# A change to a kernel

A Trainium2 kernel in raw Bass. Each change is traced through the code before it is run; then its result is given, and at the end why.

## The inputs

From the reference program:

~~~python
kernel_name = 'mk_dlrm_tower_d1_rec_r8_2623c5'
~~~

The reference program's inputs, by name, type and shape:

~~~text
dense_ctx: float32 [512, 16]
ids: int32 [512, 40]
tbl_0: float32 [125000, 64]
tbl_1: float32 [12500, 64]
tbl_2: float32 [1000, 64]
tbl_3: float32 [1000, 64]
tbl_4: float32 [1000, 64]
tbl_5: float32 [125000, 64]
tbl_6: float32 [1250, 64]
tbl_7: float32 [12500, 64]
tbl_8: float32 [1250, 64]
tbl_9: float32 [12500, 64]
tbl_10: float32 [12500, 64]
tbl_11: float32 [125000, 64]
tbl_12: float32 [1000, 64]
tbl_13: float32 [12500, 64]
tbl_14: float32 [1250, 64]
tbl_15: float32 [12500, 64]
tbl_16: float32 [1250, 64]
tbl_17: float32 [1000, 64]
tbl_18: float32 [1250, 64]
tbl_19: float32 [1250, 64]
tbl_20: float32 [1250, 64]
tbl_21: float32 [1250, 64]
tbl_22: float32 [1250, 64]
tbl_23: float32 [1250, 64]
tbl_24: float32 [1000, 64]
tbl_25: float32 [1250, 64]
tbl_26: float32 [12500, 64]
tbl_27: float32 [1000, 64]
tbl_28: float32 [1000, 64]
tbl_29: float32 [1000, 64]
tbl_30: float32 [1250, 64]
tbl_31: float32 [1250, 64]
tbl_32: float32 [1000, 64]
tbl_33: float32 [1000, 64]
tbl_34: float32 [1000, 64]
tbl_35: float32 [1000, 64]
tbl_36: float32 [1000, 64]
tbl_37: float32 [1000, 64]
tbl_38: float32 [1250, 64]
tbl_39: float32 [1250, 64]
W_top1: float32 [796, 512]
b_top1: float32 [512]
W_top2: float32 [512, 256]
b_top2: float32 [256]
W_top3: float32 [256, 1]
L0_rec_W: float32 [780, 64, 64]
~~~

## The kernel

This version passes the check below.

~~~python
from contextlib import ExitStack
import concourse.bass as bass
from concourse import mybir
F32 = mybir.dt.float32
I32 = mybir.dt.int32
ALU = mybir.AluOpType
ACT = mybir.ActivationFunctionType
ROWS = 128
BANK = 512
FIELDS = 40
DIM = 64
BATCH = 512
DENSE = 16
CHUNKS = BATCH // ROWS
UNITS = FIELDS // 2
QUAD = 32
ROUND = 4
DUO_SLOTS = 3
PROD_ROUNDS = 4
PROD_SLOTS = PROD_ROUNDS * ROUND
LAG = 2
GATHER_SLOTS = 4
W_SLOTS = 8
PAIRED = 12
QUADS = (UNITS - PAIRED) // 2
BLOCK_ROUNDS = QUAD // 4
DENSE_AT = 104
GATHERS_A_ROUND = 2
def pair_index(i, j):
    return i * FIELDS - i * (i + 1) // 2 + (j - i - 1)
HOT_FIELDS = [2, 3, 4, 12]
HOT_UNITS = len(HOT_FIELDS) // 2
LANES = 125
HOT_SLOTS = 3
FIELD_ORDER = HOT_FIELDS + [f for f in range(FIELDS) if f not in HOT_FIELDS]
def fields_of(u):
    return FIELD_ORDER[2 * u], FIELD_ORDER[2 * u + 1]
class Plan:
    def __init__(self):
        pairs = []
        for u in range(PAIRED):
            pairs += [("pair", k, u) for k in range(u)]
            if u % 2:
                pairs.append(("own", u - 1, u))
        assert len(pairs) % ROUND == 0
        self.rounds = [pairs[i:i + ROUND] for i in range(0, len(pairs), ROUND)]
        self.quad_start = []
        inside = []
        for c in range(QUADS):
            u = PAIRED + 2 * c
            self.quad_start.append(len(self.rounds))
            inside += [("pair", u, u + 1), ("own", u, u + 1)]
            if len(inside) == ROUND:
                self.rounds.append(inside)
                inside = []
            for k in range(0, u, 2):
                self.rounds.append([("low", k, c), ("low", k + 1, c), ("high", k, c), ("high", k + 1, c)])
        assert not inside
        self.duos = [d for r in self.rounds for d in r]
        self.blocks = -(-len(self.rounds) // BLOCK_ROUNDS)
        self.tail_rows = 4 * (len(self.rounds) - BLOCK_ROUNDS * (self.blocks - 1))
        self.first_shared = self.quad_start[1] - 2
        self.added = [r for r in range(self.first_shared, len(self.rounds)) if self.is_quad(r)]
    def is_quad(self, r):
        return self.rounds[r][0][0] == "low"
    def first_round(self, u):
        if u >= PAIRED:
            return self.quad_start[(u - PAIRED) // 2]
        return next(d for d, duo in enumerate(self.duos) if u in duo[1:]) // ROUND
    def transposed_at(self, u):
        if u >= PAIRED:
            return ROUND * (self.first_round(u) - 2 + u % 2)
        return next(d for d, duo in enumerate(self.duos) if u in duo[1:])
    def tile_pairs(self, d, half):
        kind, k, c = self.duos[d]
        if kind == "own":
            a, b = fields_of(c if half else k)
            return ((b, a, slice(0, DIM)), None) if half else (None, (a, b, slice(0, DIM)))
        i = fields_of(k)[half]
        if kind == "pair":
            return tuple((i, j, slice(0, DIM)) for j in fields_of(c))
        part = slice(0, DIM // 2) if kind == "low" else slice(DIM // 2, DIM)
        u = PAIRED + 2 * c
        return tuple((i, j, part) for j in fields_of(u) + fields_of(u + 1))
    def place(self, d, half):
        r, n = divmod(d, ROUND)
        row = 4 * (r % BLOCK_ROUNDS)
        if not self.is_quad(r):
            row += 2 * (n // 2)
        return r // BLOCK_ROUNDS, 2 * (n % 2) + half, row
def dlrm_tower(nc, ids, hot_ids, lane_rows, tables, w1_in, w2_in, head_in, dense_in, w_in, identity, selector, out):
    plan = Plan()
    NBLK = plan.blocks
    H1 = w1_in.shape[2]
    H2 = w2_in.shape[2]
    M1, M2 = H1 // ROWS, H2 // ROWS
    TAIL_K = DENSE_AT + DENSE
    with ExitStack() as ctx:
        def sb(name, shape, dt=F32):
            return ctx.enter_context(nc.sbuf_tensor(name, shape, dt))
        def psum(name, shape):
            return ctx.enter_context(nc.psum_tensor(name, shape, F32))
        def sem(name):
            return ctx.enter_context(nc.semaphore(name))
        ids_sb = sb("ids_sb", [ROWS, CHUNKS, FIELDS], I32)
        ident = sb("ident", [ROWS, ROWS])
        select = sb("select", [ROWS, 2, 2 * QUAD])
        per_lane = lane_rows.shape[1]
        hot_ids_sb = sb("hot_ids_sb", [LANES, HOT_UNITS, 2, BATCH], I32)
        lane_rows_sb = sb("lane_rows_sb", [LANES, per_lane])
        hot_tables = sb("hot_tables", [LANES, HOT_UNITS, 2, per_lane * DIM])
        hot = sb("hot", [LANES, HOT_SLOTS, 2, BATCH])
        gathered = sb("gathered", [ROWS, GATHER_SLOTS, CHUNKS, 2 * DIM])
        x = sb("x", [ROWS, UNITS, BATCH])
        x_quad = sb("x_quad", [ROWS, 2 * QUADS, BATCH])
        w = sb("w", [ROWS, W_SLOTS, ROUND, ROWS])
        prod = sb("prod", [ROWS, PROD_SLOTS, 2, BATCH])
        zT = sb("zT", [ROWS, NBLK, BATCH])
        w1 = sb("w1", [ROWS, NBLK, H1])
        w2 = sb("w2", [ROWS, M1, H2])
        head = sb("head", [ROWS, M1 + 2 * M2])
        y_row = sb("y_row", [1, BATCH])
        h1 = [prod[:, m // 2, m % 2, :] for m in range(M1)]
        h2 = [prod[:, M1 // 2 + m // 2, m % 2, :] for m in range(M2)]
        b1, b2, w3 = head[:, 0:M1], head[:, M1:M1 + M2], head[:, M1 + M2:M1 + 2 * M2]
        y_ps = psum("y_ps", [ROWS, DUO_SLOTS, 2, BANK])
        z_ps = psum("z_ps", [ROWS, BANK])
        t_ps = psum("t_ps", [ROWS, BANK])
        h1_ps = [t_ps[:, :], y_ps[:, 0, 0, :], y_ps[:, 0, 1, :], y_ps[:, 1, 0, :]]
        h2_ps = [y_ps[:, 1, 1, :], y_ps[:, 2, 0, :]]
        out_ps = y_ps[0:1, 2, 1, :]
        assert M1 == len(h1_ps) and M2 == len(h2_ps)
        ids_loaded = sem("ids_loaded")
        ident_loaded = sem("ident_loaded")
        select_loaded = sem("select_loaded")
        head_loaded = sem("head_loaded")
        w1_loaded = sem("w1_loaded")
        dense_loaded = sem("dense_loaded")
        lane_rows_loaded = sem("lane_rows_loaded")
        hot_ids_loaded = [sem(f"hot_ids_loaded{u}") for u in range(HOT_UNITS)]
        hot_tables_loaded = [sem(f"hot_tables_loaded{u}") for u in range(HOT_UNITS)]
        hot_ready = sem("hot_ready")
        hot_used = sem("hot_used")
        w_loaded = [sem(f"w_loaded{s}") for s in range(W_SLOTS)]
        unit_gathered = [sem(f"unit_gathered{s}") for s in range(GATHER_SLOTS)]
        unit_transposed = sem("unit_transposed")
        x_ready = sem("x_ready")
        quad_ready = sem("quad_ready")
        y_ready = sem("y_ready")
        prod_ready = sem("prod_ready")
        added = [sem(f"added{s}") for s in range(PROD_ROUNDS)]
        summed = sem("summed")
        z_saved = sem("z_saved")
        tail_saved = sem("tail_saved")
        h1_summed = sem("h1_summed")
        h1_ready = sem("h1_ready")
        h2_summed = sem("h2_summed")
        h2_ready = sem("h2_ready")
        out_summed = sem("out_summed")
        out_ready = sem("out_ready")
        out_stored = sem("out_stored")
        block = ctx.enter_context(nc.Block())
        @block.sync
        def _(sp):
            sp.dma_start(ids_sb[:, :, :], ids).then_inc(ids_loaded, 16)
            for u in range(HOT_UNITS):
                sp.dma_start(hot_ids_sb[:, u, :, :],
                             hot_ids[u:u + 1, :, :].broadcast_to([LANES, 2, BATCH])).then_inc(hot_ids_loaded[u], 16)
            sp.dma_start(ident[:, :], identity).then_inc(ident_loaded, 16)
            for r in range(len(plan.rounds)):
                slot = r % W_SLOTS
                if r == 2:
                    sp.wait_ge(x_ready, 1)
                if r >= W_SLOTS:
                    sp.wait_ge(y_ready, ROUND * (r - W_SLOTS + 1))
                sp.dma_start(w[:, slot, :, :], w_in[:, ROUND * r:ROUND * (r + 1), :]).then_inc(w_loaded[slot], 16)
            sp.wait_ge(out_ready, 1)
            sp.dma_start(out.rearrange("b o -> o b"), y_row[:, :]).then_inc(out_stored, 16)
            sp.wait_ge(out_stored, 16)
        @block.gpsimd
        def _(pool):
            pool.wait_ge(ids_loaded, 16)
            def gather(g):
                u, part = divmod(g, 2 * CHUNKS)
                s, c = divmod(part, CHUNKS)
                f = fields_of(u)[s]
                slot = u % GATHER_SLOTS
                if part == 0 and u >= HOT_UNITS + GATHER_SLOTS:
                    pool.wait_ge(unit_transposed, u - HOT_UNITS - GATHER_SLOTS + 1)
                nc.gpsimd.indirect_dma_start(
                    gathered[:, slot, c, s * DIM:(s + 1) * DIM], None, tables[f][:, :],
                    bass.IndirectOffsetOnAxis(ap=ids_sb[:, c, f:f + 1], axis=0),
                ).then_inc(unit_gathered[slot], 16)
            gathers = 2 * CHUNKS * UNITS
            g = 2 * CHUNKS * HOT_UNITS
            while g < 2 * CHUNKS * (PAIRED + 4):
                gather(g)
                g += 1
            for r in range(plan.first_shared, len(plan.rounds)):
                for _ in range(GATHERS_A_ROUND):
                    if g < gathers:
                        gather(g)
                        g += 1
                if r in plan.added:
                    for n in range(2):
                        low = (ROUND * r + n) % PROD_SLOTS
                        high = low + 2
                        pool.wait_ge(prod_ready, ROUND * r + n + 3)
                        pool.dma_start(prod[:, low, :, :], prod[:, high, :, :],
                                       accum_op=ALU.add).then_inc(added[plan.added.index(r) % PROD_ROUNDS], 16)
        @block.scalar
        def _(act):
            act.dma_start(lane_rows_sb[:, :], lane_rows).then_inc(lane_rows_loaded, 16)
            for u in range(HOT_UNITS):
                for s, f in enumerate(fields_of(u)):
                    act.dma_start(hot_tables[:, u, s, :],
                                  tables[f].rearrange("(p q) e -> p (q e)", q=per_lane)).then_inc(
                                      hot_tables_loaded[u], 16)
            act.dma_start(select[:, :, :], selector).then_inc(select_loaded, 16)
            act.dma_start(head[:, :], head_in).then_inc(head_loaded, 16)
            act.dma_start(zT[DENSE_AT:TAIL_K, NBLK - 1, :], dense_in).then_inc(dense_loaded, 16)
            def save_x(u):
                if u < HOT_UNITS:
                    act.wait_ge(hot_used, per_lane * (u + 1))
                else:
                    act.wait_ge(unit_transposed, u - HOT_UNITS + 1)
                nc.scalar.copy(x[:, u, :], t_ps[:, :]).then_inc(x_ready, 1)
                if u >= PAIRED:
                    act.wait_ge(x_ready, u + 1)
                    for s in range(2):
                        for h in range(2):
                            n = 2 * (u % 2) + s
                            last = nc.scalar.copy(x_quad[n * QUAD:(n + 1) * QUAD, u - PAIRED - u % 2 + h, :],
                                                  x[s * DIM + h * QUAD:s * DIM + (h + 1) * QUAD, u, :])
                    last.then_inc(quad_ready, 1)
            def save_z(b):
                act.wait_ge(summed, BLOCK_ROUNDS * (b + 1))
                nc.scalar.copy(zT[:, b, :], z_ps[:, :]).then_inc(z_saved, 1)
            for r in range(len(plan.rounds)):
                for d in range(ROUND * r, ROUND * (r + 1)):
                    for u in range(UNITS):
                        if plan.transposed_at(u) == d:
                            save_x(u)
                if r == 12:
                    act.dma_start(w1[:, :, :], w1_in).then_inc(w1_loaded, 16)
                    act.dma_start(w2[:, :, :], w2_in).then_inc(w1_loaded, 16)
                if (r - LAG) % BLOCK_ROUNDS == BLOCK_ROUNDS - 1 and r >= LAG:
                    save_z((r - LAG) // BLOCK_ROUNDS)
            act.wait_ge(summed, len(plan.rounds))
            nc.scalar.copy(zT[0:3 * QUAD, NBLK - 1, :], z_ps[0:3 * QUAD, :]).then_inc(z_saved, 1)
            act.wait_ge(head_loaded, 16)
            for m in range(M1):
                act.wait_ge(h1_summed, m + 1)
                nc.scalar.activation(h1[m], h1_ps[m], ACT.Relu, bias=b1[:, m:m + 1]).then_inc(h1_ready, 1)
            for m in range(M2):
                act.wait_ge(h2_summed, m + 1)
                nc.scalar.activation(h2[m], h2_ps[m], ACT.Relu, bias=b2[:, m:m + 1]).then_inc(h2_ready, 1)
            act.wait_ge(out_summed, 1)
            nc.scalar.copy(y_row[:, :], out_ps).then_inc(out_ready, 1)
        @block.vector
        def _(dve):
            dve.wait_ge(lane_rows_loaded, 16)
            for u in range(HOT_UNITS):
                dve.wait_ge(hot_ids_loaded[u], 16)
                for q in range(per_lane):
                    n = per_lane * u + q
                    if n >= HOT_SLOTS:
                        dve.wait_ge(hot_used, n - HOT_SLOTS + 1)
                    nc.vector.tensor_scalar(hot[:, n % HOT_SLOTS, :, :], hot_ids_sb[:, u, :, :],
                                            lane_rows_sb[:, q:q + 1], None, ALU.is_equal).then_inc(hot_ready, 1)
            have = {"x": 0, "quads": 0}
            for d, (kind, k, c) in enumerate(plan.duos):
                r = d // ROUND
                if kind in ("low", "high"):
                    if c >= have["quads"]:
                        have["quads"] = c + 1
                        dve.wait_ge(quad_ready, 2 * have["quads"])
                    n = 2 * c if kind == "low" else 2 * c + 1
                    factor = x_quad[:, n:n + 1, :].broadcast_to([ROWS, 2, BATCH])
                else:
                    if c >= have["x"]:
                        have["x"] = c + 1
                        dve.wait_ge(x_ready, have["x"])
                    if kind == "own":
                        factor = x[:, k:k + 2, :]
                    else:
                        factor = x[:, c:c + 1, :].broadcast_to([ROWS, 2, BATCH])
                dve.wait_ge(y_ready, d + 1)
                if d % ROUND == 0 and r >= PROD_ROUNDS:
                    dve.wait_ge(summed, r - PROD_ROUNDS + 1)
                nc.vector.tensor_tensor(prod[:, d % PROD_SLOTS, :, :], y_ps[:, d % DUO_SLOTS, :, :], factor,
                                        ALU.mult).then_inc(prod_ready, 1)
            dve.wait_ge(summed, len(plan.rounds))
            nc.vector.tensor_copy(zT[3 * QUAD:3 * QUAD + plan.tail_rows, NBLK - 1, :],
                                  z_ps[3 * QUAD:3 * QUAD + plan.tail_rows, :]).then_inc(tail_saved, 1)
        @block.tensor
        def _(pe):
            def pick_unit(u):
                pe.wait_ge(hot_tables_loaded[u], 32)
                if u:
                    pe.wait_ge(x_ready, u)
                for q in range(per_lane):
                    n = per_lane * u + q
                    pe.wait_ge(hot_ready, n + 1)
                    for s in range(2):
                        last = nc.tensor.matmul(t_ps[s * DIM:(s + 1) * DIM, :],
                                                hot_tables[:, u, s, q * DIM:(q + 1) * DIM],
                                                hot[:, n % HOT_SLOTS, s, :], start=q == 0, stop=q == per_lane - 1)
                    last.then_inc(hot_used, 1)
            def transpose_unit(u):
                turn = (u - HOT_UNITS) // GATHER_SLOTS + 1
                pe.wait_ge(unit_gathered[u % GATHER_SLOTS], 16 * 2 * CHUNKS * turn)
                pe.wait_ge(x_ready, u)
                for c in range(CHUNKS):
                    last = nc.tensor.transpose(t_ps[:, c * ROWS:(c + 1) * ROWS],
                                               gathered[:, u % GATHER_SLOTS, c, :], ident[:, :])
                last.then_inc(unit_transposed, 1)
            have = {"x": 0}
            def interact(d):
                kind, k, c = plan.duos[d]
                r = d // ROUND
                if d % ROUND == 0:
                    pe.wait_ge(w_loaded[r % W_SLOTS], 16 * (r // W_SLOTS + 1))
                need = (c if kind == "own" else k) + 1
                if need > have["x"]:
                    pe.wait_ge(x_ready, need)
                    have["x"] = need
                if d >= DUO_SLOTS:
                    pe.wait_ge(prod_ready, d - DUO_SLOTS + 1)
                for half in range(2):
                    rows = slice(half * DIM, half * DIM + DIM)
                    u = k + half if kind == "own" else k
                    last = nc.tensor.matmul(y_ps[:, d % DUO_SLOTS, half, :], w[rows, r % W_SLOTS, d % ROUND, :],
                                            x[rows, u, :], start=True, stop=True)
                last.then_inc(y_ready, 1)
            def sum_round(r):
                b, _, row = plan.place(ROUND * r, 0)
                quad = plan.is_quad(r)
                if row == 0 and b:
                    pe.wait_ge(z_saved, b)
                closes = row == QUAD - 4 or r == len(plan.rounds) - 1
                if r in plan.added:
                    turn, slot = divmod(plan.added.index(r), PROD_ROUNDS)
                    pe.wait_ge(added[slot], 32 * (turn + 1))
                    duos = range(ROUND * r, ROUND * r + 2)
                else:
                    pe.wait_ge(prod_ready, ROUND * (r + 1))
                    duos = range(ROUND * r, ROUND * (r + 1))
                for d in duos:
                    for half in range(2):
                        _, q, row = plan.place(d, half)
                        last = nc.tensor.matmul(z_ps[q * QUAD:(q + 1) * QUAD, :],
                                                select[:, 1 if quad else 0, QUAD - row:2 * QUAD - row],
                                                prod[:, d % PROD_SLOTS, half, :],
                                                start=(r % BLOCK_ROUNDS == 0 and d < ROUND * r + 2),
                                                stop=closes and d >= duos[-1] - 1)
                last.then_inc(summed, 1)
            def layer1(m, blocks):
                for b in blocks:
                    rows = slice(0, TAIL_K if b == NBLK - 1 else ROWS)
                    last = nc.tensor.matmul(h1_ps[m], w1[rows, b, m * ROWS:(m + 1) * ROWS], zT[rows, b, :],
                                            start=(b == 0), stop=(b == NBLK - 1))
                return last
            pe.wait_ge(ident_loaded, 16)
            for r in range(len(plan.rounds)):
                for d in range(ROUND * r, ROUND * (r + 1)):
                    for u in range(UNITS):
                        if plan.transposed_at(u) == d:
                            if u < HOT_UNITS:
                                pick_unit(u)
                            else:
                                transpose_unit(u)
                    interact(d)
                if r == LAG:
                    pe.wait_ge(select_loaded, 16)
                if r >= LAG:
                    sum_round(r - LAG)
            sum_round(len(plan.rounds) - LAG)
            pe.wait_ge(w1_loaded, 32)
            pe.wait_ge(z_saved, NBLK - 1)
            layer1(0, range(NBLK - 1))
            for r in range(len(plan.rounds) - LAG + 1, len(plan.rounds)):
                sum_round(r)
            for m in range(1, M1):
                layer1(m, range(NBLK - 1))
            pe.wait_ge(dense_loaded, 16)
            pe.wait_ge(z_saved, NBLK)
            pe.wait_ge(tail_saved, 1)
            for m in range(M1):
                layer1(m, [NBLK - 1]).then_inc(h1_summed, 1)
            for m in range(M2):
                for k in range(M1):
                    if m == 0:
                        pe.wait_ge(h1_ready, k + 1)
                    last = nc.tensor.matmul(h2_ps[m], w2[:, k, m * ROWS:(m + 1) * ROWS], h1[k],
                                            start=(k == 0), stop=(k == M1 - 1))
                last.then_inc(h2_summed, 1)
            pe.wait_ge(head_loaded, 16)
            for k in range(M2):
                pe.wait_ge(h2_ready, k + 1)
                last = nc.tensor.matmul(out_ps, w3[:, k:k + 1], h2[k], start=(k == 0), stop=(k == M2 - 1))
            last.then_inc(out_summed, 1)
def kernel(**inputs):
    import numpy as np
    import concourse.bacc as bacc
    from concourse.bass_utils import run_bass_kernel_spmd
    plan = Plan()
    identity = np.eye(ROWS, dtype=np.float32)
    selector = np.zeros((ROWS, 2, 2 * QUAD), np.float32)
    for e in range(ROWS):
        selector[e, 0, QUAD + e // DIM] = 1.0
        selector[e, 1, QUAD + e // QUAD] = 1.0
    W = np.asarray(inputs["L0_rec_W"])
    w_rows = np.zeros((ROWS, len(plan.duos), ROWS), np.float32)
    W_top1 = np.asarray(inputs["W_top1"])
    w1_rows = np.zeros((ROWS, plan.blocks, W_top1.shape[1]), np.float32)
    for d in range(len(plan.duos)):
        for half in range(2):
            b, q, row = plan.place(d, half)
            for side, pair in enumerate(plan.tile_pairs(d, half)):
                if pair is None:
                    continue
                i, j, part = pair
                p = pair_index(min(i, j), max(i, j))
                n = part.stop - part.start
                w_rows[half * DIM:(half + 1) * DIM, d, side * n:(side + 1) * n] = (W[p] if i < j else W[p].T)[:, part]
                w1_rows[q * QUAD + row + side, b] = W_top1[p]
    pairs = FIELDS * (FIELDS - 1) // 2
    w1_rows[DENSE_AT:DENSE_AT + DENSE, plan.blocks - 1] = W_top1[pairs:]
    def by_rows(a):
        a = np.asarray(a)
        return a.reshape(-1, ROWS, a.shape[-1] if a.ndim > 1 else 1).transpose(1, 0, 2)
    w2_rows = by_rows(inputs["W_top2"])
    head = np.concatenate([by_rows(inputs[n])[:, :, 0] for n in ("b_top1", "b_top2", "W_top3")], axis=1)
    nc = bacc.Bacc("TRN2", target_bir_lowering=False, num_devices=1)
    arrays = {}
    def given(name, array):
        array = np.ascontiguousarray(array)
        arrays[name] = array
        return nc.dram_tensor(name, array.shape, mybir.dt.from_np(array.dtype), kind="ExternalInput").ap()
    hot_rows = inputs[f"tbl_{HOT_FIELDS[0]}"].shape[0]
    lane_rows = np.arange(hot_rows, dtype=np.float32).reshape(LANES, -1)
    hot_ids = np.asarray(inputs["ids"])[:, HOT_FIELDS].T.reshape(HOT_UNITS, 2, BATCH)
    tables = [given(f"in_tbl_{f}", inputs[f"tbl_{f}"]) for f in range(FIELDS)]
    ids = given("ids_rows", np.asarray(inputs["ids"]).reshape(CHUNKS, ROWS, FIELDS).transpose(1, 0, 2))
    out = nc.dram_tensor("out_0", (BATCH, 1), F32, kind="ExternalOutput").ap()
    dlrm_tower(nc, ids, given("hot_ids", hot_ids), given("lane_rows", lane_rows), tables, given("w1_rows", w1_rows), given("w2_rows", w2_rows), given("head_rows", head),
               given("dense_rows", np.asarray(inputs["dense_ctx"]).T), given("w_rows", w_rows),
               given("identity", identity), given("selector", selector), out)
    r = run_bass_kernel_spmd(nc, [arrays], core_ids=[0])
    return r.results[0]["out_0"]
~~~

## The check

Each version is built for the chip and then run in the instruction-level simulator with its race detector on. The run must end, and the outputs must be finite and agree with the reference within bounds. A version can fail by a data race, a semaphore race, a deadlock, NaN or inf, wrong values, a read of memory that it has not written, or a refusal by the build. The simulator fills memory that was never written with NaN and refuses most reads of bytes that still belong to an earlier tile. The race detector takes semaphore waits and drains, with what follows from them, as order. Queue order serves between TensorE's matmuls and transposes, except in the row-tile case below; on another engine it does not order a compute instruction's write after an earlier compute instruction's read, whatever the distance. It also counts as data races, when nothing orders them, two engines on one PSUM bank and 32-partition quadrant, reads included; two matmuls from different row tiles of one tiling mode into one bank and quadrant; and two Pool instructions in which different Q7 cores both read or both write the same 16 partitions, the cores being counted from each operand's start partition. A wait on an engine's compute instruction covers its earlier compute instructions. Most reads of SBUF or PSUM bytes last written under another tensor's name are refused, padding included.

## Change 1, to the kernel above

~~~diff
--- before.py
+++ after.py
@@ -16,11 +16,11 @@
 QUAD = 32
 ROUND = 4
 DUO_SLOTS = 3
-PROD_ROUNDS = 4
+PROD_ROUNDS = 5
 PROD_SLOTS = PROD_ROUNDS * ROUND
-LAG = 2
+LAG = 3
 GATHER_SLOTS = 4
-W_SLOTS = 8
+W_SLOTS = 6
 PAIRED = 12
 QUADS = (UNITS - PAIRED) // 2
 BLOCK_ROUNDS = QUAD // 4
@@ -60,7 +60,19 @@
         self.blocks = -(-len(self.rounds) // BLOCK_ROUNDS)
         self.tail_rows = 4 * (len(self.rounds) - BLOCK_ROUNDS * (self.blocks - 1))
         self.first_shared = self.quad_start[1] - 2
-        self.added = [r for r in range(self.first_shared, len(self.rounds)) if self.is_quad(r)]
+        self.added_by_pool = []
+        self.added_by_dma = []
+        shared = CHUNKS * 2 * (UNITS - PAIRED - 4) // GATHERS_A_ROUND
+        for r in range(self.first_shared, len(self.rounds) - 2):
+            if not self.is_quad(r):
+                continue
+            if r < self.first_shared + shared:
+                if r % 3:
+                    self.added_by_dma.append(r)
+            elif r % 2:
+                self.added_by_dma.append(r)
+            else:
+                self.added_by_pool.append(r)
     def is_quad(self, r):
         return self.rounds[r][0][0] == "low"
     def first_round(self, u):
@@ -109,10 +121,10 @@
         hot_ids_sb = sb("hot_ids_sb", [LANES, HOT_UNITS, 2, BATCH], I32)
         lane_rows_sb = sb("lane_rows_sb", [LANES, per_lane])
         hot_tables = sb("hot_tables", [LANES, HOT_UNITS, 2, per_lane * DIM])
-        hot = sb("hot", [LANES, HOT_SLOTS, 2, BATCH])
         gathered = sb("gathered", [ROWS, GATHER_SLOTS, CHUNKS, 2 * DIM])
         x = sb("x", [ROWS, UNITS, BATCH])
         x_quad = sb("x_quad", [ROWS, 2 * QUADS, BATCH])
+        hot = x_quad[0:LANES, 2 * (QUADS - HOT_SLOTS):2 * QUADS, :]
         w = sb("w", [ROWS, W_SLOTS, ROUND, ROWS])
         prod = sb("prod", [ROWS, PROD_SLOTS, 2, BATCH])
         zT = sb("zT", [ROWS, NBLK, BATCH])
@@ -148,7 +160,8 @@
         quad_ready = sem("quad_ready")
         y_ready = sem("y_ready")
         prod_ready = sem("prod_ready")
-        added = [sem(f"added{s}") for s in range(PROD_ROUNDS)]
+        added = sem("added")
+        dma_added = [sem(f"dma_added{s}") for s in range(PROD_ROUNDS)]
         summed = sem("summed")
         z_saved = sem("z_saved")
         tail_saved = sem("tail_saved")
@@ -201,13 +214,16 @@
                     if g < gathers:
                         gather(g)
                         g += 1
-                if r in plan.added:
-                    for n in range(2):
-                        low = (ROUND * r + n) % PROD_SLOTS
-                        high = low + 2
+                for n in range(2):
+                    low = prod[:, (ROUND * r + n) % PROD_SLOTS, :, :]
+                    high = prod[:, (ROUND * r + n) % PROD_SLOTS + 2, :, :]
+                    if r in plan.added_by_pool:
                         pool.wait_ge(prod_ready, ROUND * r + n + 3)
-                        pool.dma_start(prod[:, low, :, :], prod[:, high, :, :],
-                                       accum_op=ALU.add).then_inc(added[plan.added.index(r) % PROD_ROUNDS], 16)
+                        nc.gpsimd.tensor_tensor(low, low, high, ALU.add).then_inc(added, 1)
+                    elif r in plan.added_by_dma:
+                        turn = plan.added_by_dma.index(r)
+                        pool.wait_ge(prod_ready, ROUND * r + n + 3)
+                        pool.dma_start(low, high, accum_op=ALU.add).then_inc(dma_added[turn % PROD_ROUNDS], 16)
         @block.scalar
         def _(act):
             act.dma_start(lane_rows_sb[:, :], lane_rows).then_inc(lane_rows_loaded, 16)
@@ -266,7 +282,7 @@
                     n = per_lane * u + q
                     if n >= HOT_SLOTS:
                         dve.wait_ge(hot_used, n - HOT_SLOTS + 1)
-                    nc.vector.tensor_scalar(hot[:, n % HOT_SLOTS, :, :], hot_ids_sb[:, u, :, :],
+                    nc.vector.tensor_scalar(hot[:, 2 * (n % HOT_SLOTS):2 * (n % HOT_SLOTS) + 2, :], hot_ids_sb[:, u, :, :],
                                             lane_rows_sb[:, q:q + 1], None, ALU.is_equal).then_inc(hot_ready, 1)
             have = {"x": 0, "quads": 0}
             for d, (kind, k, c) in enumerate(plan.duos):
@@ -305,10 +321,12 @@
                     for s in range(2):
                         last = nc.tensor.matmul(t_ps[s * DIM:(s + 1) * DIM, :],
                                                 hot_tables[:, u, s, q * DIM:(q + 1) * DIM],
-                                                hot[:, n % HOT_SLOTS, s, :], start=q == 0, stop=q == per_lane - 1)
+                                                hot[:, 2 * (n % HOT_SLOTS) + s, :], start=q == 0, stop=q == per_lane - 1)
                     last.then_inc(hot_used, 1)
             def transpose_unit(u):
                 turn = (u - HOT_UNITS) // GATHER_SLOTS + 1
+                if u == HOT_UNITS:
+                    pe.wait_ge(ident_loaded, 16)
                 pe.wait_ge(unit_gathered[u % GATHER_SLOTS], 16 * 2 * CHUNKS * turn)
                 pe.wait_ge(x_ready, u)
                 for c in range(CHUNKS):
@@ -339,9 +357,12 @@
                 if row == 0 and b:
                     pe.wait_ge(z_saved, b)
                 closes = row == QUAD - 4 or r == len(plan.rounds) - 1
-                if r in plan.added:
-                    turn, slot = divmod(plan.added.index(r), PROD_ROUNDS)
-                    pe.wait_ge(added[slot], 32 * (turn + 1))
+                if r in plan.added_by_pool:
+                    pe.wait_ge(added, 2 * (plan.added_by_pool.index(r) + 1))
+                    duos = range(ROUND * r, ROUND * r + 2)
+                elif r in plan.added_by_dma:
+                    turn, slot = divmod(plan.added_by_dma.index(r), PROD_ROUNDS)
+                    pe.wait_ge(dma_added[slot], 32 * (turn + 1))
                     duos = range(ROUND * r, ROUND * r + 2)
                 else:
                     pe.wait_ge(prod_ready, ROUND * (r + 1))
@@ -361,7 +382,6 @@
                     last = nc.tensor.matmul(h1_ps[m], w1[rows, b, m * ROWS:(m + 1) * ROWS], zT[rows, b, :],
                                             start=(b == 0), stop=(b == NBLK - 1))
                 return last
-            pe.wait_ge(ident_loaded, 16)
             for r in range(len(plan.rounds)):
                 for d in range(ROUND * r, ROUND * (r + 1)):
                     for u in range(UNITS):
~~~

### Trace

1. Inventory of the diff, in order.
 - Constants: `PROD_ROUNDS` 4 to 5 (`prod` has 20 slots), `LAG` 2 to 3, `W_SLOTS` 8 to 6.
 - `Plan`: `added` is replaced by `added_by_pool` and `added_by_dma`, which skip the last two rounds.
 - `hot` becomes a view of `x_quad`.
 - Semaphores: one `added` for Pool, and `dma_added[0..4]`.
 - Pool block: adds through `nc.gpsimd.tensor_tensor` or the accumulating DMA.
 - Vector and TensorE index `hot` by `2 * (n % HOT_SLOTS)`.
 - The `ident_loaded` wait moves into `transpose_unit`.
 - `sum_round` has three branches.

2. Round counts. Units 0 to 11 give 66 "pair" and 6 "own" duos, 72 in all, so 18 rounds. For c=0 two duos wait in `inside` and 6 rounds follow, reaching 24. For c=1 the mixed round is 24 and 7 more follow, reaching 32. c=2 adds 8, reaching 40. c=3 adds the mixed round 40 and 9 more. Total 50 rounds, `blocks` = ceil(50/8) = 7, `tail_rows` = 4 * (50 - 48) = 8, and `quad_start` = [18, 24, 32, 40].

3. Space. `prod` grows by 4 * 2 * 512 * 4 = 16384 bytes per partition. `hot` frees 3 * 2 * 512 * 4 = 12288, and `w` frees 2 * 4 * 128 * 4 = 4096. The net change is 0 bytes.

4. Does the `hot` view collide with `x_quad`? `QUADS` is 4, so the view is columns 2 to 7 on partitions 0 to 124. `hot[:, 0:2, :]`, `[:, 2:4, :]` and `[:, 4:6, :]` are the three slots, shape [125, 2, 512], matching `hot_ids_sb[:, u, :, :]`. Vector's reuse waits `hot_used` at n - 2, which covers TensorE's last read of that slot. Scalar first writes columns 2 and 3 at u=14, after `unit_transposed` of 13. That transpose follows all of `pick_unit` on TensorE, which waited for every `hot_ready`, so the reads and the Vector writes are both behind it. The tensor name is `x_quad` on both sides.

5. Is a `w` slot overwritten early? Round r waits `y_ready` at 4 * (r - 5). At r=6 that is 4, after the four duos of round 0; at r=49 it is 176, after round 43, the slot's former user. `w_loaded[slot]` is waited at 16 * (r // 6 + 1), and the next load of a slot needs the former one consumed. Nothing overlaps.

6. `prod` reuse. At r=5 Vector waits `summed` at 1, for slots 0 to 3. TensorE issues `sum_round(0)` at loop trip 3, before `interact` of round 5. At r=49 Vector needs `summed` 45, and `sum_round(44)` runs at trip 47. No cycle here.

7. Pool adds. With `first_shared` = 22 and `shared` = 8 * 4 // 2 = 16, rounds 22 to 37 go to DMA when r % 3 is nonzero. Rounds 38 to 47 alternate: odd to DMA, even to Pool, with mixed round 40 skipped. For r=38, n=0: low is slot 152 % 20 = 12, high 14, and the wait is `prod_ready` 155, after duo 154. For n=1: slots 13 and 15, wait 156. Both operands and the output are fp32 in SBUF, legal for Pool. TensorE waits `added` 2, 4, ... before reading low; since `summed` follows, Vector cannot overwrite high during Pool's read.

8. Can different DMA rounds mix on one `dma_added` semaphore? Slot users are five indices apart, hence at least five rounds apart. The later DMA waits for products that Vector made after `summed` passed the earlier round, and that needed TensorE's full wait of 32 * (turn + 1). The Trainium skill's DMA page warns that in-flight DMAs sharing a semaphore make intermediate counts meaningless; here only the two halves of one round share it and the full 32 is awaited.

9. Pool gathers: 128 are issued first, then 32 over rounds 22 to 37. Unit 16 ends in round 25 and is transposed in round 30; unit 19 ends in round 37 and is transposed in round 39. Its slot wait is `unit_transposed` 14, unit 15, done at round 23. No cycle. The moved `ident_loaded` wait precedes the first transpose, and the hot matmuls do not read `ident`.

10. Does `LAG` = 3 agree across engines? TensorE's loop performs `sum_round(r - 3)`, so trip 49 sums round 46. Then `sum_round(len(plan.rounds) - LAG)` is round 47, and the tail loop has rounds 48 and 49. Every round is summed once.

11. Scalar's side is `if (r - LAG) % BLOCK_ROUNDS == BLOCK_ROUNDS - 1 and r >= LAG: save_z(...)`, with r in 0 to 49. The first trip that fires is r=10, giving `save_z(0)` and `z_saved` 1. A middle one is r=26, `save_z(2)`. The last possible is r=42, `save_z(4)`, giving `z_saved` 5. Block 5 needs r - 3 = 47, r = 50, which the loop never reaches. With the former `LAG` of 2 it fired at r=49.

12. Is block 5 saved elsewhere? After the loop Scalar has `act.wait_ge(summed, len(plan.rounds))`, that is 50, and then a copy into `zT[0:3 * QUAD, NBLK - 1, :]`, block 6. No other increment of `z_saved` exists. TensorE, after `sum_round(47)` with `summed` = 48, executes `pe.wait_ge(z_saved, NBLK - 1)`, that is 6. The value is 5. Scalar waits for `summed` 50, and the two missing sums are behind TensorE's wait. Vector waits for `summed` 50 as well, and SP for `out_ready`. All stop.

13. Is anything met before that? Earlier blocks agree: `sum_round(40)` at trip 43 needs `z_saved` 5, delivered by Scalar's trip 42 once `summed` is 40, which TensorE reached at trip 42. No race or unwritten read was found in steps 4 to 9, and the build sees only legal shapes.

14. Weighing: the missing `save_z(5)` is certain on every schedule, independent of timing. The forecast is a deadlock between TensorE's wait for `z_saved` 6 and Scalar's wait for `summed` 50, near the end of the run.

Verdict before the run: it deadlocks (chance of passing: 3 in 100).

### Result

The version deadlocked.

~~~text
DeadlockException: Deadlock detected!
simulate(): machine quiescent with 31 timeline(s) still parked — deadlock:
  Core 0: ACT waits for PE, PE waits for ACT.
  Core 0: ACT is stuck at I-786 (TensorCopy, kernel.py:266): summed (Sem134) is 48 and must be >= 50. PE I-2506 (Matmult, kernel.py:373) would add 1, but comes 14 instructions after I-2491, where PE is stuck; 1 more instruction would add to it.
  Core 0: PE is stuck at I-2491 (Matmult, kernel.py:382): z_saved (Sem135) is 5 and must be >= 6. ACT I-786 (TensorCopy, kernel.py:266) would add 1, but ACT
~~~

## Trying a fix

Steps 11 and 12 found this fault: PE parked with `z_saved` at 5 of 6, ACT with `summed` at 48 of 50, the message's last line being cut off. A repair must issue block 5's save after Scalar's loop, before it waits for `summed` 50, and keep `LAG` 3.

~~~diff
--- before.py
+++ after.py
@@ -263,4 +263,6 @@
                 if (r - LAG) % BLOCK_ROUNDS == BLOCK_ROUNDS - 1 and r >= LAG:
                     save_z((r - LAG) // BLOCK_ROUNDS)
+            for b in range((len(plan.rounds) - LAG) // BLOCK_ROUNDS, NBLK - 1):
+                save_z(b)
             act.wait_ge(summed, len(plan.rounds))
             nc.scalar.copy(zT[0:3 * QUAD, NBLK - 1, :], z_ps[0:3 * QUAD, :]).then_inc(z_saved, 1)
~~~

The added range is 47 // 8 = 5 up to 6, so only block 5 is saved, once `summed` is 48. That count precedes TensorE's wait for `z_saved` 6, and the final copy then gives 7. Rounds 48 and 49 wait on `prod_ready`, and the tail's banks are free by then. No space changes. A race that the deadlock hid, perhaps around Pool's adds, is the remaining risk; the recount found none. Chance of passing: 90 in 100.

The patched version passed the check.

The run confirms that the missing save was the fault and that nothing else fails the check, Pool's adds included; the patched version was not run on a chip. The patch cures the fault and gives up no part of the change. "must issue block 5's save after Scalar's loop" is too narrow: a save inside the loop, at trip 49, would serve as well, since Scalar may wait there for `summed` 48: that sum, `sum_round(47)`, comes before TensorE's wait for `z_saved` 6.

## Why change 1 failed

The deciding rule comes from the code: each awaited count needs an increment that does not lie behind that wait. With the former lag, Scalar's loop reached every full block, so the lines after it had only the last block to copy; nothing ties them to `LAG`. The repair also makes the missing data copy, not only the count. A chip would hang too (not run), since the Trainium skill's page Debugging Trainium Hangs lists unsatisfiable semaphore waits as a cause.

The trace in hindsight. The verdict before the run was right. Steps 11 and 12 decided it: the firing condition was run to its last trip, and the counts found there match the message exactly. Step 9 has a false number: "128 are issued first". The index `g` starts at 2 * 4 * 2 = 16 and stops at 8 * 16 = 128, so 112 gathers come first; the 32 later ones and the rounds given are correct. The result confirms step 13 that nothing stopped the run earlier, and the patched version's pass settles for the checker the doubts about the `hot` view, the Pool adds and `dma_added`, whose lines it leaves unchanged.

To carry over. When a lag constant changes in a software-pipelined kernel, run each engine's lagged condition to the last loop trip and recount which iterations fall to the epilogue, on the saving engine as well as the summing one.
